# A change to a kernel

A Trainium2 kernel in raw Bass. Each change is traced through the code before it is run; then its result is given, and at the end why.

## The inputs

From the reference program:

~~~python
kernel_name = 'mk_adaln_attn_ffn_d1_seqx_r4_c9ca4f'
~~~

The reference program's inputs, by name, type and shape:

~~~text
x: float32 [4, 512, 512]
fside_BxSxS_0: float32 [4, 512, 512]
cond_512: float32 [4, 128]
L0_cond_w: float32 [512]
L0_cond_u: float32 [512]
L0_attn_ln1_g: float32 [512]
L0_attn_ln1_b: float32 [512]
L0_attn_ln2_g: float32 [512]
L0_attn_ln2_b: float32 [512]
L0_attn_tm_w: float32 [512]
L0_attn_tm_u: float32 [512]
L0_attn_tm_mu_r: float32 [512]
L0_attn_tm_mu_k: float32 [512]
L0_attn_tm_mu_v: float32 [512]
L0_attn_tm_Wr: float32 [512, 512]
L0_attn_tm_Wk: float32 [512, 512]
L0_attn_tm_Wv: float32 [512, 512]
L0_attn_tm_Wout: float32 [512, 512]
L0_attn_cm_mu_r: float32 [512]
L0_attn_cm_mu_k: float32 [512]
L0_attn_cm_Wr: float32 [512, 512]
L0_attn_cm_Wk: float32 [512, 512]
L0_attn_cm_Wv: float32 [512, 512]
L0_cond2_w: float32 [512]
L0_cond2_u: float32 [512]
L0_ffn_gate_w: float32 [32, 512]
L0_ffn_gate_bias: float32 [32]
L0_ffn_fc1_w: float32 [256, 512]
L0_ffn_fc2_w: float32 [512, 256]
L0_ffn_w1: float32 [32, 256, 256]
L0_ffn_w2: float32 [32, 256, 256]
L0_ffn_shared_up_w: float32 [1024, 512]
L0_ffn_shared_down_w: float32 [512, 1024]
~~~

## The kernel

This version passes the check below. Parts that the changes do not touch are left out, as marked.

~~~python
import math
from contextlib import ExitStack
import concourse.bass as bass
from concourse import mybir
F32 = mybir.dt.float32
ALU = mybir.AluOpType
ACT = mybir.ActivationFunctionType
AX = mybir.AxisListType
P = 128
VECTORS = ['cond_w', 'cond2_w', 'cond_u', 'cond2_u', 'tm_u', 'ln1_g', 'ln1_b', 'ln2_g', 'ln2_b',
           'mu_r', 'mu_k', 'mu_v', 'cm_mu_r', 'cm_mu_k']
SQUARES = ['Wr', 'Wk', 'Wv', 'Wout', 'cWr', 'cWk', 'cWv']
# ... lines 13 to 27 left out
def build(nc, A):
    B, C, T = A['xT'].shape
    K = C // P
    E = A['gateT'].shape[1]
    LAT = A['fc1T'].shape[1]
    KL = LAT // P
    INTER = A['w1T'].shape[2]
    KI = INTER // P
    SH = A['upT'].shape[1]
    KS = SH // P
    TT = T // P
    NT = B * TT
    G = 4
    EG = E // G
    TOPG, TOPK = 2, 8
    SLOT_BLOCKS = -(-((B * T * TOPK + E * (P - 1)) // P) // 4) * 4
    assert T == 512 and C == 512 and B == 4 and K == 4
    ROW = LAT + 24
    AT_W, AT_POS, AT_TOKEN = LAT, LAT + TOPK, LAT + 2 * TOPK
# ... lines 47 to 51 left out
    with ctx:
# ... lines 53 to 83 left out
        MIXES = ['mu_r', 'mu_k', 'mu_v', 'cm_mu_r', 'cm_mu_k']
        mix_columns = place(3, len(MIXES), K)
        MUG, RESTG, FIRSTB = (mix_columns[:, n] for n in range(3))
        XN = place(B, K, T)
        kept = top[0]
        W = {n: place(K, C) for n in SQUARES}
        H = place(K, T)
        MR, MK, MV = (place(K, T) for _ in range(3))
        NR, NK = (place(K, T) for _ in range(2))
        PROD = place(K, T)
        R2S = place(K, T)
        K2S = MK
        vec = R2S[:, 0, 0:len(VECTORS) * K].rearrange("p (v k) -> p v k", k=K)
        SIGS = place(2, T)
        SRt, SKt = SIGS[:, 0], SIGS[:, 1]
        XA = place(K, T)
        XF = place(K, T)
        RS, TMP = (place(T) for _ in range(2))
        decay, scratch32 = (TMP[:, n * 32:n * 32 + 2 * K * B].rearrange("p (w k b) -> p w k b", w=2, k=K) for n in range(2))
        def side(b, m):
            if isinstance(b, int) and b == B - 1:
                return XA[:, 2 + m] if m < 2 else SIGS[:, m - 2]
            if m < 2:
                return Q2[:, m]
            return XA[:, m - 2] if isinstance(b, int) and b == B - 2 else NK[:, m - 2]
        def side_made(b, m):
            if isinstance(b, int) and b >= B - 2:
                return 8 * (B - 1) + K * (b - B + 2) + m + 1
            return 8 * (b + 1) + ORDER.index((1, m)) + 1
        def xs_out(b, m):
            return XS[:, b, m] if isinstance(b, int) and b == B - 1 else side(b, m)
        at_keys = top[0]
        KV = place(2, T)
        EK, EV = (place(T) for _ in range(2))
        EU, EUV = (place(2, T) for _ in range(2))
        F = place(2, 2, T)
        INV = place(T)
        Q2 = place(2, T)
        ZROW = NR[:, 0, 0:ROW]
        ZEROS = 8
        RKV = ((0, 1, 2), (3, 4, 7))
        O_BANK = (0, 1, 3, 4)
        def mix_banks(b):
            if isinstance(b, int) and b == B - 1:
                return dict(k2=(3, 4, 0, 1), r2=(7, 2, 3, 4), v2=(0, 1, 7, 2))
            return dict(k2=(0, 1, 3, 4), r2=(2, 7, 0, 1), v2=(3, 4, 2, 7))
        def V(name, k):
            return vec[:, VECTORS.index(name), k:k + 1]
        DECAY = psum[:, 6, 0:2 * K * B].rearrange("p (w k b) -> p w k b", w=2, k=K)
        STAT = psum[:, 5, :]
        def dcol_of(table, it):
            return table[:, it['w'], it['k'], bass.ds(it['b'], 1)]
        def column(table, name, k):
            return table[:, MIXES.index(name), k:k + 1]
        def mixed(which):
            return (MIXES[:3], (MR, MK, MV)) if which == 1 else (MIXES[:2:-1], (NK, NR))
        def bank(n):
            return psum[:, n, :]
        S = {n: sem(n) for n in '''
            params_loaded ones_ready cond_summed cond_ready rest_ready log_exp columns_ready
            keys_clipped keys_exp bonus_exp ev_ready euv_ready fwd_done bwd_done den_ready num_ready inv_ready scaled_by_inv fin_done
            gates_ready
            k_loaded0 k_loaded1
            first_x_loaded xa_loaded sigx_ready y_tile
            z1_ready sq1_ready mean1_done var1_done rs1_ready norm1_ready own1_ready mix1_ready
            z2_ready sq2_ready mean2_done var2_done rs2_ready norm2_ready own2_ready mix2_ready mix_columns shifts_ready
            r_mm k_mm v_mm o_mm r2_mm k2_mm v2_mm
            r_evac k_evac v_evac o_evac r2_evac k2_evac k2_ready v2_evac
# ... lines 152 to 158 stand in the diff
            t1_mm xT_copied m1_mm h_relu h_ready t2_mm hT_copied m2_mm y_copied
            combined yT_mm yT_ready fc2_loaded fc2_mm out_ready out_stored0
            '''.split()}
        w_loaded = {n: sem("loaded_" + n) for n in SQUARES}
        xs_in = [sem(f"xs_in{b}") for b in range(B)]
        y_added = [sem(f"y_added{r}") for r in range(RING)]
        sums_loaded = [sem(f"sums_loaded{b}") for b in range(B)]
        def item(i, half, b, k, w, par):
            return dict(i=i, half=half, b=b, k=k, w=w, par=par, prev=None)
        first_items = [item(k, k // 2, 0, k, 0, k % 2) for k in range(K)]
        ORDER = [(1, 0)] + [(0, k) for k in range(K)] + [(1, k) for k in range(1, K)]
        def body_items(b):
            return [item(8 * b + j, 4 * b + j // 2, b - 1 if w else b + 1, k, w, j % 2)
                    for j, (w, k) in enumerate(ORDER)]
        second_items = [item(K + k, (K + k) // 2, 1, k, 0, k % 2) for k in range(K)]
        last_items = [item(8 * (B - 1) + j, 4 * (B - 1) + j // 2, B - 2 + j // K, j % K, 1, j % 2) for j in range(8)]
        def view(dram, b):
            return dram[b].rearrange("(k p) t -> p k t", p=P)
        NB = SLOT_BLOCKS
        NP = NB // 2
        top[0] = kept
        W1 = place(E, KL, INTER)
        top[0] = kept
        XS = place(B, K, T)
        UPW = place(K, SH)
        DOWNW = place(KS, C)
        assert top[0] == kept + E * KL * INTER
        region2 = top[0]
        W2 = place(E, KI, LAT)
        end2 = top[0]
        top[0] = region2
        place(8)
        FG = place(K, LAT + E)
        BIAS = place(E)
        SC = place(NT, E)
        assert top[0] <= region2 + K * T
        SB, SEL, EQ, PRE, RM, CW = (place(NT, E) for _ in range(6))
        M8 = place(NT * G, 8)
        GS, GM, OFF = (place(NT, G) for _ in range(3))
        RK, RE = (place(NT, G, G) for _ in range(2))
        LOWER = place(G, G)
        T8 = place(NT, 8)
        CNT, TOT = (place(NT) for _ in range(2))
        COL, INC = (place(E, NT) for _ in range(2))
        RM2 = place(E, NT)
        MANY = place(E, NT)
        NBK, ENDB, START = (place(E) for _ in range(3))
        EBL = place(NB, E)
        EQ3 = arena[:, top[0] - NB * E:top[0] - NB * E + NT * TOPK * E]\
            .rearrange("p (n j e) -> p n j e", n=NT, j=TOPK)
        EBF = place(NB)
        STRICT = place(P)
        JCOL = place(NT)
        ICOL = place(NB)
        assert top[0] <= end2, (top[0], end2)
        top[0] = kept
        YB = place(B, RING, TT, LAT)
        assert top[0] <= region2
        top[0] = region2
        YL = place(2, KL, T)
        YR = place(NT, LAT)
        YP = place(2, TT, LAT)
        assert top[0] <= end2
        top[0] = end2
        HS = place(KS, T)
        hs_end = top[0]
        assert top[0] <= at_keys
        top[0] = at_keys
        XLR = place(NT, ROW)
        rings_end = top[0]
        IDENT = place(P)
        POS = place(NT, TOPK)
        POSU = POS.bitcast(mybir.dt.uint32)
        TOKEN = place(NT)
        SLOT = place(NB)
        EB = place(NB)
        EBU = EB.bitcast(mybir.dt.uint32)
        DEST = place(NB)
        DESTU = DEST.bitcast(mybir.dt.uint32)
        WS = place(NB)
        EQW = place(2, 2, TOPK)
        FC2 = place(KL, C)
        after = top[0]
        top[0] = end2
        XTB = place(2, 2, KL, P)
        HB = place(2, 2, INTER)
        HTB = place(2, 2, KI, P)
        assert top[0] <= hs_end
        XGB = place(4, 2, ROW)
        YO = place(4, 2, LAT)
        assert top[0] <= rings_end
        top[0] = after
        def ld(sp, dst, name):
            return sp.dma_start(dst, A[name].rearrange("(k p) d -> p k d", p=P))
        def pair(dram, i):
            return dram[bass.ds(2 * i, 2)].rearrange("c p d -> p c d")
        def xg_load(sp, i, q, h):
            if not (isinstance(i, int) and i < 4):
                sp.wait_ge(S['t1_mm'], i - 3)
                sp.wait_ge(S['meta_ready'], i - 3)
                sp.sem_inc(S['sp_settled'], 1)
            sp.dma_start(XGB[:, q], pair(slots_in, i)).then_inc(S[f'xg_loaded{q}'], 16)
        def stored(b):
            return 16 * (2 * b + 3)
        def front_done(eng):
            for q in range(2):
                eng.wait_ge(S[f'xs_stored{q}'], stored(B - 2))
            eng.wait_ge(S['xs_ready'], 4 * B)
        def part2_early_sp(sp, bs):
            if 0 in bs:
                sp.wait_ge(S['v_mm'], 4 * B)
                ld(sp, FG[:, :, 0:LAT], 'fc1T').then_inc(S['fg_loaded'], 16)
                ld(sp, FG[:, :, LAT:], 'gateT').then_inc(S['fg_loaded'], 16)
                sp.dma_start(BIAS, A['bias'].partition_broadcast(P)).then_inc(S['bias_loaded'], 16)
            for q in range(2):
                sp.wait_ge(S[f'xs_stored{q}'], stored(bs[-1]))
            for b in bs:
                sp.dma_start(XS[:, b], view(xs_dram, b)).then_inc(xs_in[b], 16)
            if 0 not in bs:
                sp.wait_ge(S['r2_mm'], 4 * B)
                ld(sp, UPW, 'upT').then_inc(S['up_loaded'], 16)
        def part2_sp(sp):
            front_done(sp)
            ld(sp, DOWNW, 'downT').then_inc(S['down_loaded'], 16)
            w1 = A['w1T'].rearrange("e (k p) i -> p e k i", p=P)
            w2 = A['w2T'].rearrange("e (k p) i -> p e k i", p=P)
            quarter = E // 4
            def load_w1(n):
                sp.dma_start(W1[:, n * quarter:(n + 1) * quarter], w1[:, n * quarter:(n + 1) * quarter])\
                  .then_inc(S['w1_loaded'], 16)
            sp.wait_ge(S['routed'], 2)
            ld(sp, FC2, 'fc2T').then_inc(S['fc2_loaded'], 16)
            for e in range(0, E, quarter):
                sp.dma_start(W2[:, e:e + quarter], w2[:, e:e + quarter]).then_inc(S['w2_loaded'], 16)
            sp.wait_ge(S['up_mm'], KS * 2)
            load_w1(0)
# ... lines 295 to 303 stand in the diff
                for q in range(4):
                    xg_load(sp, 4 * h + q + 4, q, h)
            for r in range(RING):
                sp.wait_ge(y_added[r], 16 * (NB // RING))
            for b in range(B):
                for r in range(RING):
                    sp.dma_start(YB[:, b, r], sums[r][b * T:(b + 1) * T].rearrange("(n p) d -> p n d", p=P))\
                      .then_inc(sums_loaded[b], 16)
            for b in range(B):
                for m in range(K):
                    sp.wait_ge(S['out_ready'], 4 * b + m + 1)
                    sp.dma_start(view(A['out'], b)[:, m, :], XN[:, b, m]).then_inc(S['out_stored0'], 16)
            sp.wait_ge(S['out_stored0'], 16 * B * K)
        def part3_pool(pool):
            front_done(pool)
            pool.wait_ge(S['v2_mm'], 4 * B)
            pool.memset(IDENT, 0.0)
            pool.memset(STRICT, 1.0).then_inc(S['ident_ready'], 1)
            pool.wait_ge(S['ident_ready'], 1)
            pool.affine_select(out=IDENT, in_=IDENT, compare_op=ALU.not_equal, fill=1.0, base=0,
                               pattern=[[-1, P]], channel_multiplier=1)
            pool.affine_select(out=STRICT, in_=STRICT, compare_op=ALU.is_gt, fill=0.0, base=0,
                               pattern=[[1, P]], channel_multiplier=-1)
            pool.iota(JCOL, pattern=[[P, NT]], base=0, channel_multiplier=0, allow_small_or_imprecise_dtypes=True)
            pool.iota(TOKEN, pattern=[[P, NT]], base=0, channel_multiplier=1, allow_small_or_imprecise_dtypes=True)
            pool.iota(SLOT, pattern=[[P, NB]], base=1, channel_multiplier=1, allow_small_or_imprecise_dtypes=True)
            pool.iota(ICOL, pattern=[[1, NB]], base=0, channel_multiplier=0,
                      allow_small_or_imprecise_dtypes=True).then_inc(S['ident_ready'], 1)
            pool.wait_ge(S['routed'], 1)
            pool.wait_ge(S['rows_copied'], NT)
            for q in range(2):
                pool.wait_ge(S[f'slots_zeroed{q}'], 16 * ZEROS // 2)
            rows_in = slots_in.rearrange("i p d -> (i p) d")
            for n in range(NT):
# ... lines 338 to 347 stand in the diff
                pool.wait_ge(S['meta_ready'], i + 1)
                for c in range(2):
                    g = 2 * i + c
                    if g >= RING:
                        pool.wait_ge(y_added[g % RING], 16 * (g // RING))
# ... lines 353 to 358 stand in the diff
                b, tt = divmod(n, TT)
                if n == 0:
                    pe.wait_ge(S['fg_loaded'], 32)
                if tt == 0:
                    pe.wait_ge(*((xs_in[b], 16) if b < B - 1 else (S['xs_ready'], 4 * B)))
                if n == 8:
                    pe.wait_ge(S['v2_evac'], 4 * B)
                if 3 <= n < 8 or n >= 11:
                    pe.wait_ge(S['rows_copied'], n - 2)
                    pe.wait_ge(S['logits_copied'], n - 2)
                for k in range(K):
                    ins = pe.matmul(bank(FG_BANK[n])[:, 0:LAT + E], XS[:, b, k, tt * P:(tt + 1) * P], FG[:, k],
                                    start=(k == 0), stop=(k == K - 1))
                ins.then_inc(S['fg_mm'], 1)
        def logits(act, tiles):
            for n in tiles:
                act.wait_ge(S['fg_mm'], n + 1)
                act.activation(SC[:, n], bank(FG_BANK[n])[:, LAT:LAT + E], ACT.Copy).then_inc(S['logits_copied'], 1)
        def rows(dve, tiles):
            for n in tiles:
                dve.wait_ge(S['logits_copied'], n + 1)
                dve.tensor_copy(XLR[:, n, 0:LAT], bank(FG_BANK[n])[:, 0:LAT]).then_inc(S['rows_copied'], 1)
        def part2_pe(pe):
            def product(out, w, x, m, kt):
# ... lines 383 to 408 stand in the diff
                pe.wait_ge(S['ident_ready'], 2)
# ... lines 410 to 419 stand in the diff
                        for c in range(2)]
            def t1(i, q, h):
                pe.wait_ge(S[f'xg_loaded{q}'], 16 * h + 16)
                if not (isinstance(i, int) and i < 2):
                    pe.wait_ge(S['xT_copied'], i - 1)
                for c in range(2):
                    for k in range(KL):
                        ins = pe.transpose(bank(q % 2)[:, (c * KL + k) * P:(c * KL + k + 1) * P],
                                           XGB[:, q, c, k * P:(k + 1) * P], IDENT)
                ins.then_inc(S['t1_mm'], 1)
            def m1(i, q, h, e):
                pe.wait_ge(S['xT_copied'], i + 1)
                if not (isinstance(i, int) and i < 2):
                    pe.wait_ge(S['h_relu'], i - 1)
                for c in range(2):
                    for k in range(KL):
                        ins = pe.matmul(bank(2 + q % 2)[:, c * INTER:(c + 1) * INTER], XTB[:, q % 2, c, k],
                                        W1[:, bass.ds(e[c], 1), k].rearrange("p o i -> p (o i)"),
                                        start=(k == 0), stop=(k == KL - 1))
                ins.then_inc(S['m1_mm'], 1)
            def t2(i, q, h):
                pe.wait_ge(S['h_ready'], i + 1)
                if not (isinstance(i, int) and i < 2):
                    pe.wait_ge(S['hT_copied'], i - 1)
                for c in range(2):
                    for k in range(KI):
                        ins = pe.transpose(bank(4 + q % 2)[:, (c * KI + k) * P:(c * KI + k + 1) * P],
                                           HB[:, q % 2, c, k * P:(k + 1) * P], IDENT)
                ins.then_inc(S['t2_mm'], 1)
            def m2(i, q, h, e):
                pe.wait_ge(S['hT_copied'], i + 1)
                if not (isinstance(i, int) and i < 2):
                    pe.wait_ge(S['y_copied'], i - 1)
                for c in range(2):
                    for k in range(KI):
                        ins = pe.matmul(bank(6 + q % 2)[:, c * LAT:(c + 1) * LAT], HTB[:, q % 2, c, k],
                                        W2[:, bass.ds(e[c], 1), k].rearrange("p o i -> p (o i)"),
                                        start=(k == 0), stop=(k == KI - 1))
                ins.then_inc(S['m2_mm'], 1)
            def four(h, first, last):
                known = {}
                for q in range(4):
                    def at(f, d, *more):
                        f(4 * h + q + d, (q + d) % 4, h + (q + d) // 4, *more)
                    if not (last and q > 2):
                        known[q + 1] = experts(4 * h + q + 1)
                    if q < 2 and not (first and q == 0):
                        known[q - 1] = experts(4 * h + q - 1)
                    if not (last and q > 1):
                        at(t1, 2)
                    if not (last and q > 2):
                        at(m1, 1, known[q + 1])
# ... lines 472 to 478 stand in the diff
            pe.wait_ge(S['up_relu'], KS * B)
            t1(0, 0, 0)
            t1(1, 1, 0)
            m1(0, 0, 0, experts(0))
            four(0, True, False)
            with pe.Fori(1, NP // 4 - 1) as h:
                four(h, False, False)
            four(NP // 4 - 1, False, True)
            m2(NP - 1, 3, NP // 4 - 1, experts(NP - 1))
            def latent(b):
                pe.wait_ge(S['combined'], b + 1)
                if b >= 2:
                    pe.wait_ge(S['yT_ready'], KL * (b - 1))
                for k in range(KL):
                    for tt in range(TT):
                        ins = pe.transpose(bank(3 + 2 * (b % 2) + k)[:, tt * P:(tt + 1) * P],
                                           YR[:, b * TT + tt, k * P:(k + 1) * P], IDENT)
                    ins.then_inc(S['yT_mm'], 1)
            def fc2(b):
                pe.wait_ge(S['yT_ready'], KL * (b + 1))
                for m in range(K):
                    if b:
                        pe.wait_ge(S['out_ready'], 4 * (b - 1) + m + 1)
                    product(bank((7, 0, 1, 2)[m]), FC2, [YL[:, b % 2, k] for k in range(KL)], m, KL)\
                        .then_inc(S['fc2_mm'], 1)
            pe.wait_ge(S['y_copied'], NP)
            pe.wait_ge(S['fc2_loaded'], 16)
            for b in range(B):
                latent(b)
                fc2(b)
        def part2_act(act, step):
            logits(act, range(8, NT))
            front_done(act)
            act.wait_ge(S['logits_copied'], NT)
            act.activation(SC, SC, ACT.Sigmoid).then_inc(S['sig_ready'], 1)
            def shared(b):
# ... lines 515 to 523 stand in the diff
            shared(0)
            shared(1)
            shared(2)
            shared(3)
            def relu(i, q, h):
                act.wait_ge(S['m1_mm'], i + 1)
                if not (isinstance(i, int) and i < 2):
                    act.wait_ge(S['t2_mm'], i - 1)
                act.activation(HB[:, q % 2].rearrange("p c i -> p (c i)"), bank(2 + q % 2), ACT.Relu)\
                   .then_inc(S['h_relu'], 1)
            def hT(i, q, h):
                act.wait_ge(S['t2_mm'], i + 1)
                if not (isinstance(i, int) and i < 2):
                    act.wait_ge(S['m2_mm'], i - 1)
                act.activation(HTB[:, q % 2].rearrange("p c k s -> p (c k s)"), bank(4 + q % 2), ACT.Copy)\
                   .then_inc(S['hT_copied'], 1)
            def result(i, q, h):
                act.wait_ge(S['m2_mm'], i + 1)
                if not (isinstance(i, int) and i < 4):
                    for c in range(2):
                        act.wait_ge(y_added[(2 * q + c) % RING], 32 * h + 16 * (q // 2) - 16)
                act.activation(YO[:, q].rearrange("p c d -> p (c d)"), bank(6 + q % 2), ACT.Copy)\
                   .then_inc(S['y_copied'], 1)
            def four(h, first, last):
                for q in range(4):
                    if not (last and q > 2):
                        relu(4 * h + q + 1, (q + 1) % 4, h + (q + 1) // 4)
                    hT(4 * h + q, q, h)
                    if not (first and q == 0):
                        result(4 * h + q - 1, (q + 3) % 4, h - (q == 0))
            relu(0, 0, 0)
            four(0, True, False)
            four(1, False, False)
            with act.Fori(2, NP // 4 - 1) as h:
                four(h, False, False)
            four(NP // 4 - 1, False, True)
            result(NP - 1, 3, NP // 4 - 1)
            for b in range(B):
                for k in range(KL):
                    act.wait_ge(S['yT_mm'], KL * b + k + 1)
                    if k == 0 and b >= 2:
                        act.wait_ge(S['fc2_mm'], 4 * (b - 1))
                    act.activation(YL[:, b % 2, k], bank(3 + 2 * (b % 2) + k), ACT.Copy).then_inc(S['yT_ready'], 1)
        def part2_dve(dve, step):
            def did(ins):
                step.did(ins)
                step.wait()
            rows(dve, range(8, NT))
            front_done(dve)
            dve.memset(XLR[:, :, LAT:ROW], 0.0)
            dve.memset(LOWER, 0.0)
            dve.memset(RM, 1.0)
            dve.memset(MANY, 1.0)
            did(dve.memset(RM2, 1.0))
            for g in range(1, G):
                dve.memset(LOWER[:, g, 0:g], 1.0)
            dve.memset(RM2[:, :, 0], 0.0)
            did(dve.memset(RM[:, :, 0], 0.0))
            dve.wait_ge(S['sig_ready'], 1)
            dve.wait_ge(S['bias_loaded'], 16)
            bias = BIAS.rearrange("p (o e) -> p o e", o=1).to_broadcast([P, NT, E])
            did(dve.tensor_tensor(SB, SC, bias, ALU.add))
            groups = SB.rearrange("p n (g e) -> p (n g) e", g=G)
            for j in range(NT * G):
                ins = dve.max(M8[:, j], groups[:, j])
            did(ins)
            did(dve.tensor_tensor(GS.rearrange("p n g -> p (n g)"), M8[:, :, 0], M8[:, :, 1], ALU.add))
            own = GS.rearrange("p n (g o) -> p n g o", o=1).to_broadcast([P, NT, G, G])
# ... lines 592 to 606 left out
            eighth = T8[:, :, TOPK - 1:TOPK].to_broadcast([P, NT, E])
# ... lines 608 to 612 left out
            did(dve.tensor_scalar(CNT, CNT, -1.0, float(TOPK), ALU.mult, ALU.add))
            over = lambda v: v.rearrange("p (n o) -> p n o", o=1).to_broadcast([P, NT, E])
# ... lines 615 to 622 left out
            did(dve.tensor_scalar(COL, bank(6).rearrange("p (n e) -> p e n", n=NT), float(C), None, ALU.mult))
            did(dve.tensor_tensor_scan(flat(INC), flat(RM2), flat(COL), 0.0, ALU.mult, ALU.add))
            total = INC[:, :, NT - 1:NT].to_broadcast([P, E, NT])
            ramp = JCOL.rearrange("p (o j) -> p o j", o=1).to_broadcast([P, E, NT])
# ... lines 627 to 633 left out
            did(dve.tensor_tensor(INC, INC, START.rearrange("p (e o) -> p e o", o=1).to_broadcast([P, E, NT]), ALU.add))
            did(dve.tensor_tensor(SB, bank(5).rearrange("p (n e) -> p n e", n=NT), INC.rearrange("p e n -> p n e"), ALU.add))
            did(dve.tensor_tensor(SB, SB, SEL, ALU.mult))
            PLACES = XLR[:, :, AT_POS:AT_POS + TOPK]
# ... lines 638 to 646 left out
            def weigh(g):
                of = slice(TT * g, TT * (g + 1))
                slot_rows = SB[:, of].rearrange("p n (o e) -> p n o e", o=1).to_broadcast([P, TT, TOPK, E])
                eight = PLACES[:, of].rearrange("p n (j o) -> p n j o", o=1).to_broadcast([P, TT, TOPK, E])
                shares = CW[:, of].rearrange("p n (o e) -> p n o e", o=1).to_broadcast([P, TT, TOPK, E])
                did(dve.tensor_tensor(EQ3[:, of], slot_rows, eight, ALU.is_equal))
                did(dve.tensor_tensor(EQ3[:, of], EQ3[:, of], shares, ALU.mult))
                dve.tensor_reduce(XLR[:, of, AT_W:AT_W + TOPK], EQ3[:, of], AX.X, ALU.add).then_inc(S['weighed'], 1)
# ... lines 655 to 661 left out
            ends = ENDB.rearrange("p (o e) -> p o e", o=1).to_broadcast([P, NB, E])
            dve.wait_ge(S['weighed'], NT // TT)
            did(dve.tensor_tensor(EBL, ends, ICOL.rearrange("p (i o) -> p i o", o=1).to_broadcast([P, NB, E]), ALU.is_le))
            down_tile(dve, 0, 3)
            did(dve.tensor_reduce(EBF, EBL, AX.X, ALU.add))
            dve.tensor_scalar(EBU, EBF, float(E - 1), None, ALU.min).then_inc(S['routed'], 1)
            down(dve, 1)
            down(dve, 2)
            down(dve, 3)
            def xT(i, q, h):
                dve.wait_ge(S['t1_mm'], i + 1)
                if not (isinstance(i, int) and i < 2):
                    dve.wait_ge(S['m1_mm'], i - 1)
                dve.tensor_copy(XTB[:, q % 2].rearrange("p c k s -> p (c k s)"), bank(q % 2)).then_inc(S['xT_copied'], 1)
            def meta(i, q):
                mine = bass.ds(2 * i, 2)
                places = SLOT[:, mine].rearrange("p (c o) -> p c o", o=1).to_broadcast([P, 2, TOPK])
                step.did(dve.tensor_tensor(EQW[:, q % 2], XGB[:, q, :, AT_POS:AT_POS + TOPK], places, ALU.is_equal))
                dve.tensor_copy(DESTU[:, mine].rearrange("p (c o) -> p c o", o=1), XGB[:, q, :, AT_TOKEN:AT_TOKEN + 1])
                step.wait()
                step.did(dve.tensor_tensor(EQW[:, q % 2], EQW[:, q % 2], XGB[:, q, :, AT_W:AT_W + TOPK], ALU.mult))
                step.wait()
                dve.tensor_reduce(WS[:, mine], EQW[:, q % 2], AX.X, ALU.add).then_inc(S['meta_ready'], 1)
            def hidden(i, q, h):
                dve.wait_ge(S['h_relu'], i + 1)
                dve.wait_ge(S['meta_ready'], i + 1)
                for c in range(2):
                    ins = dve.scalar_tensor_tensor(HB[:, q % 2, c], HB[:, q % 2, c], WS[:, bass.ds(2 * i + c, 1)],
                                                   HB[:, q % 2, c], ALU.mult, ALU.mult)
                ins.then_inc(S['h_ready'], 1)
            def four(h, last):
                for q in range(4):
                    if not (last and q > 1):
                        xT(4 * h + q + 2, (q + 2) % 4, h + (q + 2) // 4)
                        meta(4 * h + q + 2, (q + 2) % 4)
                    if not (last and q > 2):
                        hidden(4 * h + q + 1, (q + 1) % 4, h + (q + 1) // 4)
            xT(0, 0, 0)
            meta(0, 0)
            xT(1, 1, 0)
            meta(1, 1)
            hidden(0, 0, 0)
            four(0, False)
            at, one = step.base + step.n, 2 * 4
            with dve.Fori(1, NP // 4 - 1) as h:
                step.rebase(at + one * (h - 1))
                four(h, False)
                assert step.n == one, step.n
            step.rebase(at + one * (NP // 4 - 2))
            four(NP // 4 - 1, True)
            def combine(b):
                whole = YR[:, b * TT:(b + 1) * TT]
                dve.wait_ge(sums_loaded[b], 16 * RING)
                step.did(dve.tensor_tensor(whole, YB[:, b, 0], YB[:, b, 1], ALU.add))
                step.did(dve.tensor_tensor(YP[:, b % 2], YB[:, b, 2], YB[:, b, 3], ALU.add))
                step.wait()
                dve.tensor_tensor(whole, whole, YP[:, b % 2], ALU.add).then_inc(S['combined'], 1)
            def out(b):
                for m in range(K):
                    dve.wait_ge(S['fc2_mm'], 4 * b + m + 1)
                    dve.tensor_tensor(XN[:, b, m], XN[:, b, m], bank((7, 0, 1, 2)[m]), ALU.add).then_inc(S['out_ready'], 1)
            combine(0)
            combine(1)
            out(0)
            combine(2)
            out(1)
            combine(3)
            out(2)
            out(3)
# ... lines 731 to 737 stand in the diff
        block = ctx.enter_context(nc.Block())
        @block.sync
        def _(sp):
            for q in range(2):
                sp.sem_inc(S[f'xs_stored{q}'], 16)
            sp.dma_start(vec, A['vectors'].rearrange("p (v k) -> p v k", k=K)).then_inc(S['params_loaded'], 16)
            sp.dma_start(condT, A['condT']).then_inc(S['params_loaded'], 16)
            def settle():
                sp.sem_inc(S['sp_settled'], 1)
            def load_key(it):
                par = it['par']
                if not (isinstance(it['i'], int) and it['i'] < 2):
                    sp.wait_ge(S['euv_ready'], it['i'] - 1)
                settle()
                sp.dma_start(KV[:, par], view(A['fT'], it['b'])[:, it['k'], :]).then_inc(S[f'k_loaded{par}'], 16)
            def load_x(b):
                if not (isinstance(b, int) and b == 1):
                    sp.wait_ge(S['y_tile'], 4 * b)
                settle()
                sp.dma_start(XA, view(A['xT'], b)).then_inc(S['xa_loaded'], 16)
            def load_x_again(b):
                sp.dma_start(XF, view(A['xT'], b)).then_inc(S['xf_loaded'], 16)
            def store_xs(b, m):
                sp.wait_ge(S['xs_ready'], 4 * b + m + 1)
                settle()
                sp.dma_start(view(xs_dram, b)[:, m, :], side(b, m)).then_inc(S[f'xs_stored{m % 2}'], 16)
            def final(b):
                for m in range(K):
                    store_xs(b, m)
            def zero_slots(z):
                per = SLOT_BLOCKS // ZEROS
                if z == 0:
                    sp.wait_ge(S['zero_ready'], 2)
                sp.dma_start(slots_in[z * per:(z + 1) * per].rearrange("i p d -> p i d"),
                             ZROW.rearrange("p (o d) -> p o d", o=1).to_broadcast([P, per, ROW]))\
                  .then_inc(S[f'slots_zeroed{z % 2}'], 16)
            def zero_sums(r):
                sp.dma_start(sums[r].rearrange("(i p) d -> p i d", p=P),
                             ZROW[:, 0:LAT].rearrange("p (o d) -> p o d", o=1).to_broadcast([P, NT + 1, LAT]))\
                  .then_inc(S['sums_zeroed'], 16)
            def iteration(b, prev, nxt, items, following):
                for n, it in enumerate(items):
                    nx = items[n + 1] if n + 1 < len(items) else following
                    if nx is not None:
                        load_key(nx)
                    if prev and n == 0:
                        load_x_again(b - 1)
                    if not prev:
                        zero_slots(2 * n)
                        zero_slots(2 * n + 1)
                        zero_sums(n)
                    if nxt and n == 1:
                        load_x(b + 1)
                if not nxt:
                    sp.wait_ge(S['x_summed'], K * (B - 1))
                    load_x_again(b)
                    part2_early_sp(sp, range(B - 2))
                if prev:
                    final(b - 1)
            for it in first_items[:2]:
                load_key(it)
            for n in SQUARES[:3]:
                sp.dma_start(W[n], A[n].rearrange("(k p) d -> p k d", p=P)).then_inc(w_loaded[n], 16)
            for it in first_items[2:]:
                load_key(it)
            load_key(second_items[0])
            sp.dma_start(XF, view(A['xT'], 0)).then_inc(S['first_x_loaded'], 16)
            for n in SQUARES[3:]:
# ... lines 806 to 813 left out
        def _(pool):
# ... lines 815 to 844 left out
            def add_x(b, m):
# ... lines 846 to 848 left out
                whole = XN[:, bass.ds(b, 1), m].rearrange("p o t -> p (o t)")
# ... lines 850 to 863 left out
        def _(act):
# ... lines 865 to 871 left out
            act.activation(tf, bank(7)[:, 0:B], ACT.Sigmoid).then_inc(S['cond_ready'], 1)
# ... lines 873 to 888 left out
            def gates(b, m):
                act.wait_ge(S['gates_ready'], 4 * b + m)
                act.wait_ge(S['r_mm'], 4 * b + m + 1)
                act.activation(SRt, bank(RKV[m % 2][0]), ACT.Sigmoid).then_inc(S['r_evac'], 1)
                act.wait_ge(S['k_mm'], 4 * b + m + 1)
                act.activation(SKt, bank(RKV[m % 2][1]), ACT.Sigmoid, bias=tmu[:, m:m + 1]).then_inc(S['k_evac'], 1)
# ... lines 895 to 932 left out
            def receptance2(b, m):
                act.wait_ge(S['r2_mm'], 4 * b + m + 1)
                act.activation(R2S[:, m], bank(mix_banks(b)['r2'][m]), ACT.Sigmoid).then_inc(S['r2_evac'], 1)
            def key2(b, m):
                act.wait_ge(S['k2_mm'], 4 * b + m + 1)
                act.activation(K2S[:, m], bank(mix_banks(b)['k2'][m]), ACT.Relu).then_inc(S['k2_evac'], 1)
# ... lines 939 to 941 left out
            def sig_new(b):
                for m in range(K):
# ... lines 944 to 946 left out
                    act.activation((TMP, RS)[m % 2], XN[:, bass.ds(b, 1), m].rearrange("p o t -> p (o t)"), ACT.Sigmoid).then_inc(S['xnew_sig'], 1)
# ... lines 948 to 1037 left out
        def _(dve):
# ... lines 1039 to 1086 left out
            def xn(b, m):
                return XN[:, bass.ds(b, 1), m].rearrange("p o t -> p (o t)")
            def xn_all(b):
                return XN[:, bass.ds(b, 1)].rearrange("p o k t -> p (o k) t")
# ... lines 1091 to 1141 left out
            def slot(it, between=lambda: None):
# ... lines 1143 to 1149 left out
                between()
# ... lines 1151 to 1153 left out
            def product(b, m):
                dve.wait_ge(S['gates_ready'], 4 * b + m + 1)
                dve.wait_ge(S['v_mm'], 4 * b + m + 1)
                dve.tensor_tensor(PROD[:, m], PROD[:, m], bank(RKV[m % 2][2]), ALU.mult).then_inc(S['v_evac'], 1)
# ... lines 1158 to 1166 left out
            def residual(b, m):
                dve.wait_ge(S['o_mm'], 4 * b + m + 1)
                dve.tensor_tensor(xn(b, m), xn(b, m), bank(O_BANK[m]), ALU.add).then_inc(S['o_evac'], 1)
# ... lines 1170 to 1186 left out
            def mixes(which, b, between=lambda n: None):
                names, outs = mixed(which)
                for n, (name, out) in enumerate(zip(names, outs)):
# ... lines 1190 to 1196 left out
                    between(n)
            def final_a(b, m):
                dve.wait_ge(S['v2_mm'], 4 * b + m + 1)
                dve.wait_ge(S['r2_evac'], 4 * b + m + 1)
                dve.tensor_tensor(R2S[:, m], R2S[:, m], bank(mix_banks(b)['v2'][m]), ALU.mult).then_inc(S['v2_evac'], 1)
# ... lines 1202 to 1221 left out
            def iteration(b, nxt):
                items = chain(body_items(b) if nxt else last_items, body_items(b + 1)[0] if nxt else None)
                slot(items[0])
                product(b, 0)
                normalise(2, b - 1)
                slot(items[1])
                product(b, 1)
                mixes(2, b - 1)
                product(b, 2)
                product(b, 3)
# ... lines 1232 to 1270 left out
            product(0, 0)
            slot(items[1])
            slot(items[2])
            product(0, 1)
            slot(items[3])
            fin(items[3])
            product(0, 2)
            product(0, 3)
# ... lines 1279 to 1303 left out
        def _(pe):
            def product(out, w, x, m, kt, done):
                for k in range(kt):
                    ins = pe.matmul(out, w[:, k, m * P:(m + 1) * P], x[:, k], start=(k == 0), stop=(k == kt - 1))
                ins.then_inc(done, 1)
            pe.wait_ge(S['ones_ready'], 1)
            pe.wait_ge(S['params_loaded'], 32)
            pe.matmul(bank(7)[:, 0:B], ones, condT, start=True, stop=True).then_inc(S['cond_summed'], 1)
            pe.wait_ge(S['ones_ready'], 2)
            def xn(b):
                return XN[:, bass.ds(b, 1)].rearrange("p o k t -> p (o k) t")
# ... lines 1315 to 1329 left out
            def rkv(b, m, between=lambda: None):
                later = not (isinstance(b, int) and b == 0)
                for n, (name, src, done, evac) in enumerate((('Wr', MR, 'r_mm', 'r_evac'), ('Wk', MK, 'k_mm', 'k_evac'),
# ... lines 1333 to 1339 left out
                    product(bank(RKV[m % 2][n]), W[name], src, m, K, S[done])
                    if n == 0:
                        between()
            def o_proj(b, between=lambda: None):
# ... lines 1344 to 1346 left out
                for m in range(K):
# ... lines 1348 to 1352 left out
                    product(bank(O_BANK[m]), W['Wout'], PROD, m, K, S['o_mm'])
                    if m == 1:
                        between()
            def k2(b):
# ... lines 1357 to 1361 left out
                for m in range(K):
                    if last and m == 2:
                        pe.wait_ge(S['rows_copied'], 8)
                        pe.wait_ge(S['logits_copied'], 8)
                    if not last:
                        pe.wait_ge(S['k_evac'], 4 * b + (7 if m < 2 else 8))
                    product(bank(mix_banks(b)['k2'][m]), W['cWk'], NK, m, K, S['k2_mm'])
            def r2(b):
                pe.wait_ge(S['mix2_ready'], 2 * b + 2)
                for m in range(K):
                    if m >= 2:
                        pe.wait_ge(S['k2_evac'], 4 * b + m - 1)
                    elif not (isinstance(b, int) and b == B - 1):
                        pe.wait_ge(S['v_evac'], 4 * b + 7 + m)
                    product(bank(mix_banks(b)['r2'][m]), W['cWr'], NR, m, K, S['r2_mm'])
            def v2(b, m):
# ... lines 1378 to 1381 left out
                product(bank(mix_banks(b)['v2'][m]), W['cWv'], K2S, m, K, S['v2_mm'])
# ... lines 1383 to 1446 left out
~~~

## The check

Each version is built for the chip and then run in the instruction-level simulator with its race detector on. The run must end, and the outputs must be finite and agree with the reference within bounds. A version can fail by a data race, a semaphore race, a deadlock, NaN or inf, wrong values, a read of memory that it has not written, or a refusal by the build. The simulator fills memory that was never written with NaN and refuses most reads of bytes that still belong to an earlier tile. The race detector takes semaphore waits and drains, with what follows from them, as order. Queue order serves between TensorE's matmuls and transposes, except in the row-tile case below; on another engine it does not order a compute instruction's write after an earlier compute instruction's read, whatever the distance. It also counts as data races, when nothing orders them, two engines on one PSUM bank and 32-partition quadrant, reads included; two matmuls from different row tiles of one tiling mode into one bank and quadrant; and two Pool instructions in which different Q7 cores both read or both write the same 16 partitions, the cores being counted from each operand's start partition. A wait on an engine's compute instruction covers its earlier compute instructions. Most reads of SBUF or PSUM bytes last written under another tensor's name are refused, padding included.

## Change 1, to the kernel above

~~~diff
--- before.py
+++ after.py
@@ -152,7 +152,7 @@
             xf_loaded x_summed
             xnew_ready xnew_sig xs_ready xs_stored0 xs_stored1
             dve_step act_step sp_settled
-            up_loaded down_loaded fg_loaded bias_loaded fg_mm logits_copied rows_copied sig_ready
+            up_loaded down_loaded down_step fg_loaded bias_loaded fg_mm logits_copied rows_copied sig_ready
             selected ranked routed ident_ready slots_zeroed0 slots_zeroed1 sums_zeroed zero_ready scattered
             weighed up_mm up_relu up_ready down_mm down_evac w1_loaded w2_loaded
             xg_loaded0 xg_loaded1 xg_loaded2 xg_loaded3 meta_ready
@@ -295,9 +295,10 @@
             sp.wait_ge(S['up_mm'], KS * B)
             load_w1(1)
             load_w1(2)
+            for k in range(0, KS, 2):
+                sp.wait_ge(S['down_step'], KS * (B - 1) + k + 2)
+                sp.dma_start(W1[:, E - KS + k:E - KS + k + 2], w1[:, E - KS + k:E - KS + k + 2]).then_inc(S['w1_loaded'], 16)
             sp.wait_ge(S['scattered'], 16 * NT * TOPK)
-            sp.wait_ge(S['down_mm'], K * B)
-            load_w1(3)
             for i in range(4):
                 xg_load(sp, i, i, 0)
             with sp.Fori(0, NP // 4 - 1) as h:
@@ -338,10 +339,12 @@
                 if n % TT == 0:
                     pool.wait_ge(S['weighed'], n // TT + 1)
                 for j in range(TOPK):
+                    g = (n * TOPK + j) // 4
+                    if j % 4 == 0:
+                        pool.wait_ge(S['up_mm'], 5 + 3 * g // 4)
                     pool.indirect_dma_start(rows_in, bass.IndirectOffsetOnAxis(ap=POSU[:, n, j:j + 1], axis=0),
                                             XLR[:, n], None).then_inc(S['scattered'], 16)
-                if n % 2:
-                    pool.wait_ge(S['scattered'], 16 * TOPK * (n + 1))
+            pool.wait_ge(S['scattered'], 16 * TOPK * NT)
             pool.wait_ge(S['sums_zeroed'], 16 * RING)
             for i in range(NP):
                 pool.wait_ge(S['y_copied'], i + 1)
@@ -353,6 +356,7 @@
                     pool.indirect_dma_start(sums[g % RING], bass.IndirectOffsetOnAxis(ap=DESTU[:, g:g + 1], axis=0),
                                             YO[:, i % 4, c], None, compute_op=ALU.add)\
                         .then_inc(y_added[g % RING], 16)
+        DOWN_BANK = (2, 3, 4, 7)
         FG_BANK = [n % 3 if n < 8 else 5 + n % 3 for n in range(NT)]
         def fg_tiles(pe, tiles):
             for n in tiles:
@@ -383,26 +387,32 @@
                 for k in range(kt):
                     ins = pe.matmul(out, w[:, k, m * P:(m + 1) * P], x[k], start=(k == 0), stop=(k == kt - 1))
                 return ins
-            def shared(b, between=lambda: None, after=KS - 1):
-                if b == 0:
+            def up(n):
+                b, m = divmod(n, KS)
+                if n == 0:
                     pe.wait_ge(S['up_loaded'], 16)
-                if b < B - 1:
+                if m == 0 and b < B - 1:
                     pe.wait_ge(xs_in[b], 16)
-                for m in range(KS):
-                    n = KS * b + m
-                    if n >= 3:
-                        pe.wait_ge(S['up_relu'], n - 2)
-                    product(bank(n % 3), UPW, [XS[:, b, k] for k in range(K)], m, K).then_inc(S['up_mm'], 1)
-                    if m == after:
-                        between()
-                pe.wait_ge(S['up_ready'], KS // 2 * (b + 1))
-                if b == 0:
+                if n >= 2:
+                    pe.wait_ge(S['up_relu'], n - 1)
+                product(bank(n % 2), UPW, [XS[:, b, k] for k in range(K)], m, K).then_inc(S['up_mm'], 1)
+            def down(n):
+                b, k = divmod(n, KS)
+                pe.wait_ge(S['up_ready'], n // 2 + 1)
+                if n == 0:
                     pe.wait_ge(S['down_loaded'], 16)
                 for m in range(K):
-                    n = K * b + m
-                    if n >= 2:
-                        pe.wait_ge(S['down_evac'], n - 1)
-                    product(bank(3 + n % 2), DOWNW, [HS[:, k] for k in range(KS)], m, KS).then_inc(S['down_mm'], 1)
+                    if k == 0 and b:
+                        pe.wait_ge(S['down_evac'], K * (b - 1) + m + 1)
+                    ins = pe.matmul(bank(DOWN_BANK[m]), DOWNW[:, k, m * P:(m + 1) * P], HS[:, k],
+                                    start=(k == 0), stop=(k == KS - 1))
+                    if k == KS - 1 and m < K - 1:
+                        ins.then_inc(S['down_mm'], 1)
+                if k == KS - 1:
+                    ins.then_inc(S['down_mm'], 1)
+                    pe.sem_inc(S['down_step'], 1)
+                else:
+                    ins.then_inc(S['down_step'], 1)
             fg_tiles(pe, range(8, NT))
             def ranks():
                 pe.wait_ge(S['selected'], 1)
@@ -410,10 +420,15 @@
                 pe.matmul(bank(5), STRICT, SEL.rearrange("p n e -> p (n e)"), start=True, stop=True)
                 pe.matmul(bank(6), ones, SEL.rearrange("p n e -> p (n e)"), start=True, stop=True)\
                   .then_inc(S['ranked'], 1)
-            shared(0, ranks, 5)
-            shared(1)
-            shared(2)
-            shared(3)
+            for n in range(KS * B + 2):
+                if n < KS * B:
+                    up(n)
+                if n == 2:
+                    pe.wait_ge(S['rows_copied'], NT)
+                if n >= 2:
+                    down(n - 2)
+                if n == 3:
+                    ranks()
             def experts(i):
                 return [nc.values_load(EBU[0:1, bass.ds(2 * i + c, 1)], engines=(mybir.EngineType.PE,), min_val=0,
                                        max_val=E - 1, skip_runtime_bounds_check_because="the routing caps it")
@@ -472,7 +487,7 @@
                     at(t2, 0)
                     if not (first and q == 0):
                         at(m2, -1, known[q - 1])
-            pe.wait_ge(S['w1_loaded'], 64)
+            pe.wait_ge(S['w1_loaded'], 16 * (3 + KS // 2))
             pe.wait_ge(S['w2_loaded'], 64)
             pe.wait_ge(S['routed'], 2)
             pe.wait_ge(S['down_evac'], K * B)
@@ -515,9 +530,9 @@
                 for m in range(KS):
                     n = KS * b + m
                     act.wait_ge(S['up_mm'], n + 1)
-                    if m == 0 and b:
-                        act.wait_ge(S['down_mm'], K * b)
-                    act.activation(HS[:, m], bank(n % 3), ACT.Relu).then_inc(S['up_relu'], 1)
+                    if b:
+                        act.wait_ge(S['down_step'], n - KS + 1)
+                    act.activation(HS[:, m], bank(n % 2), ACT.Relu).then_inc(S['up_relu'], 1)
                     if m % 2:
                         act.wait_ge(S['up_relu'], n + 1)
                         act.activation(HS[:, m - 1:m + 1], HS[:, m - 1:m + 1], ACT.Square).then_inc(S['up_ready'], 1)
@@ -731,7 +746,7 @@
         def down_tile(dve, b, m):
             n = K * b + m
             dve.wait_ge(S['down_mm'], n + 1)
-            dve.tensor_tensor(XN[:, b, m], XN[:, b, m], bank(3 + n % 2), ALU.add).then_inc(S['down_evac'], 1)
+            dve.tensor_tensor(XN[:, b, m], XN[:, b, m], bank(DOWN_BANK[m]), ALU.add).then_inc(S['down_evac'], 1)
         def down(dve, b):
             for m in range(K):
                 down_tile(dve, b, m)
~~~

### Trace

1. The hunks, in order.
 - Semaphore `down_step` is added.
 - SP: `load_w1(3)` and its `down_mm` wait are replaced by four two-expert loads into `W1`, each behind a `down_step` wait.
 - Pool: scatters are paced by `up_mm`. The per-pair `scattered` wait moves behind the loop.
 - `DOWN_BANK = (2, 3, 4, 7)` is added.
 - PE: `shared` is split into `up(n)` on banks 0 and 1 and `down(n)`, which accumulates k by k in four banks. `down_step` rises once per k.
 - PE main loop: the two are interleaved two steps apart, `ranks()` runs at n = 3, and a `rows_copied` wait is added.
 - The `w1_loaded` target becomes `16 * (3 + KS // 2)`.
 - ACT: the relu waits on `down_step` and reads `bank(n % 2)`.
 - DVE: `down_tile` reads `DOWN_BANK[m]`.

2. Shapes. `bank(5)` viewed as (n e) with NT = 16 gives E = 32. Two INTER columns fill a bank in `relu`, so INTER = 256; likewise LAT = 256 and KL = 2. The assert `top[0] == kept + E * KL * INTER` gives 8192 + 8·SH = 16384, so SH = 1024 and KS = 8. A `W1` expert is 512 columns. XS covers experts 0-15, UPW 16-23 and DOWNW 24-31. `DOWNW[:, k]` is exactly expert 24 + k.

3. Do the four loads touch rows still in use? For k = 0 the wait is `down_step` ≥ 26, which is down(24) and down(25), the last readers of DOWNW[0] and [1]. For k = 6 it is 32, down(31) included. Loads 0-2 keep their waits: `up_mm` 16 covers XS batches 0 and 1, and 32 covers the remaining XS and UPW. The w1 count is 3·16 + 4·16 = 112, equal to the new PE target. The indices agree; what raises count 32 is taken up in step 8.

4. Can the interleave deadlock? PE runs up(0), up(1), up(2), down(0). down(0) needs `up_ready` 1, from relu 0 and 1, which need `up_mm` 2: already issued. up(2) needs `up_relu` 1. At n = 10, up(10) needs `up_relu` 9; relu 8 needs `down_step` 1, given by down(0). Then down(8) needs `down_evac` 1 to 4, which follow `down_mm` 1 to 4 from down(7). DVE's ranking needs `ranked`, issued at n = 3, before that. On the last trips, n = 32 and 33 issue only down(30) and down(31), with `up_ready` 16. Pool's largest target is g = 31: 5 + 93 // 4 = 28, below 32, and no printed PE or DVE wait is on `scattered`. The DVE lines between `weigh` and `ends` are left out; the printed order shows no cycle.

5. PSUM banks. up(n) waits `up_relu` n − 1, hence relu n − 2, the previous reader of that bank. Banks 2, 3 and 4 were used by the final r2, v2 and k2; `fg_tiles` waits `v2_evac` 4B at n = 8, and `final_a` itself waits `r2_evac`. Bank 7 holds gate tiles 8, 11 and 14; `rows_copied` NT comes before down(0), and each row copy waits on its logits copy. That wait also clears banks 5 and 6 before `ranks()`. Each new batch waits per bank at `k == 0 and b`. The four open accumulations sit in different banks, so one start flag cannot clear another's bits. Banks 2 to 7 in the expert part stand behind `down_evac` K·B.

6. DVE counts. On k = 7, m = 0, 1, 2 each raise `down_mm`, and m = 3 does so in the last branch: four per batch. `down_tile` waits n + 1 and reads the bank whose final matmul raised it. This closes.

7. The scatters. The removed pair wait left 16 indirect DMAs in flight, all to `rows_in` at distinct slots; now more are in flight. The only reader, `xg_load`, still follows `scattered` ≥ 2048, as does Pool's combining stage. The `XLR` rows being scattered stay unwritten until then. The paced loop adds depth on the Pool queue; the Trainium skill gives no count at which this many indirect DMAs overflow.

8. `down_step`. For k = 0..6 it rides on the last matmul of the step. For k = 7 the line is `ins.then_inc(S['down_mm'], 1)` followed by `pe.sem_inc(S['down_step'], 1)`. Does that separate increment signal that the matmul has finished? The Trainium skill, page "PSUM — Partial Sum Buffer", says semaphore ops are sequencer-only instructions, that the sequencer waits only for earlier work to be dispatched, and that an increment on a trailing one is not a completion signal. No drain stands between.

9. Who relies on it? ACT, rewriting HS[7] for batch b, waits `down_step` 8b, made by such an increment. But the relu also waits `up_mm` 8b + 8, carried by up(8b + 7), which PE issues after down(8b − 1). A wait on that matmul covers earlier ones. So batches 1 to 3 are safe.

10. SP's last piece waits `down_step` 32, and no PE matmul after down(31) is waited on. Count 31 comes from down(30)'s last matmul. down(30) and down(31) both need only `up_ready` 16, so the four matmuls of down(31) can be queued together and the separate increment issued while they run. Then SP starts the DMA into `W1[:, 30:32]`, whose second half is DOWNW[7], an operand of those matmuls.

11. HS has the same exposure. XTB, HB and HTB take 3072 columns from `end2`, so `XGB` begins at HS[6]. `xg_load(sp, i, i, 0)` for i = 0 writes there. The old `down_mm` K·B wait, attached to the final matmul, is gone; `scattered` ≥ 2048 follows `up_mm` 28 only. HS[7] again depends on the separate increment.

12. Weighing. Counts, banks and waits close elsewhere. The weak place is certain in the code: SP's writes over DOWNW[7] and HS[7] are ordered after down(31) only through `pe.sem_inc`, which the skill page does not count as completion. The doubt is whether the check lets a wait on that instruction cover the matmuls before it, as it does for an ordinary PE instruction; if so, the version passes. The forecast is a data race between SP's final W1 load and the last down matmuls, held with moderate confidence.

Verdict before the run: it fails with a data race (chance of passing: 46 in 100).

### Result

The version failed with a semaphore race.

~~~text
SemaphoreRace: SP (I-290) waits for semaphore $171 down_step >= 30, which can be met by PE (I-6209) (incremented it to 30) and also by PE (I-6220) (incremented it to 32): on hardware the wait may pass after either.
~~~

## Trying a fix

Step 8 found it: I-6220 is the separate `pe.sem_inc` after down(31), giving 32; I-6209, in down(29), gives 30, SP's k = 4 target. The sequencer's increment can overtake matmul increments. Repair: count only k = 0..6 in `down_step`, leave k = 7 to `down_mm`, and retarget SP and ACT.

~~~diff
--- before.py
+++ after.py
@@ -297,5 +297,5 @@
             load_w1(2)
             for k in range(0, KS, 2):
-                sp.wait_ge(S['down_step'], KS * (B - 1) + k + 2)
+                sp.wait_ge(*((S['down_step'], (KS - 1) * (B - 1) + k + 2) if k + 2 < KS else (S['down_mm'], K * B)))
                 sp.dma_start(W1[:, E - KS + k:E - KS + k + 2], w1[:, E - KS + k:E - KS + k + 2]).then_inc(S['w1_loaded'], 16)
             sp.wait_ge(S['scattered'], 16 * NT * TOPK)
@@ -407,10 +407,7 @@
                     ins = pe.matmul(bank(DOWN_BANK[m]), DOWNW[:, k, m * P:(m + 1) * P], HS[:, k],
                                     start=(k == 0), stop=(k == KS - 1))
-                    if k == KS - 1 and m < K - 1:
+                    if k == KS - 1:
                         ins.then_inc(S['down_mm'], 1)
-                if k == KS - 1:
-                    ins.then_inc(S['down_mm'], 1)
-                    pe.sem_inc(S['down_step'], 1)
-                else:
+                if k < KS - 1:
                     ins.then_inc(S['down_step'], 1)
             fg_tiles(pe, range(8, NT))
@@ -532,5 +529,5 @@
                     act.wait_ge(S['up_mm'], n + 1)
                     if b:
-                        act.wait_ge(S['down_step'], n - KS + 1)
+                        act.wait_ge(*((S['down_step'], (KS - 1) * (b - 1) + m + 1) if m < KS - 1 else (S['down_mm'], K * b)))
                     act.activation(HS[:, m], bank(n % 2), ACT.Relu).then_inc(S['up_relu'], 1)
                     if m % 2:
~~~

Every `down_step` increment now sits on a matmul, in PE order. SP waits 23, 25 and 27, then `down_mm` 16, which covers DOWNW[7] and HS[7]. ACT waits `down_mm` 4b before rewriting HS[7], raised by down(8b - 1), issued before up(8b + 7), so no cycle arises. The new targets are the count risk; the deeper Pool scatter queue could hide a second fault. A pass is likely. Chance of passing: 85 in 100.

The patched version passed the check.

The pass confirms that with every `down_step` increment on a matmul the recounted waits hold and no second fault shows in the check; the patched version was not run on a chip. The patch cures the fault. It keeps the four paced loads and the interleave, and gives up nothing of the change. The first cause credits step 8 with the fault: that step found the weak increment, not the threshold of 30. The ACT hunk was not tested alone.

## Why change 1 failed

The deciding rule is on the Trainium skill's PSUM page: a semaphore op runs on the sequencer, which waits only for earlier matmuls to be dispatched. With 29 increments landed, the separate one can make 30 while down(29) still runs. Before the change, `sp.wait_ge(S['down_mm'], K * B)`, carried by the final matmul, stood before `load_w1(3)`.

By that page a chip could be harmed too: the DMA would overwrite `DOWNW[:, 5]` under a matmul reading it.

The trace in hindsight. Step 3 went wrong. Its reading of count 26 holds: the last separate increment stands behind `up_ready` 16, which needs up(31), issued after down(28), so 29 increments have landed before it. But the step closed with "The indices agree", deferring only count 32, and so let count 30 pass as if it named its producers. Step 8 found that `pe.sem_inc` is no completion signal, but steps 10 and 11 applied this only to down(31). An early increment also inflates the count for the waits before it: down(30) and down(31) both need only `up_ready` 16, which does not depend on down(29), so eight matmuls can be queued behind down(29) and the increment issued past them.

Step 12's "Counts, banks and waits close elsewhere" is false as well, because SP's wait for 30 does not close. The step therefore chose a data race where the checker sees a semaphore race. The exposure of DOWNW[7] and HS[7] in steps 10 and 11 follows from the same page but was not reported. The patched version lacks it, since SP waits for `down_mm` 16, carried by down(31)'s last matmul, before the last piece and every `xg_load`. Step 9's `up_mm` cover for ACT holds.

To carry over. When a semaphore mixes increments carried by an engine's instructions with a separate `sem_inc` from the same engine, test every threshold up to and including the separate increment's own count. At its own count it does not show that the instruction before it has finished, if that instruction carries no increment of this semaphore and no drain or covering wait stands between. Below that count it may stand in for an instruction still running, unless it is ordered after the wait or after the increments that the wait counts.
